# A change to a kernel

A Trainium2 kernel in Tile. Each change is traced through the code before it is run; then its result is given, and at the end why.

## The inputs

From the reference program:

~~~python
kernel_name = 'mk_xattn_ffn_d2_seqx_r4_85f874'
~~~

The reference program's inputs, by name, type and shape:

~~~text
x: float32 [8, 100, 512]
ctx_512: float32 [8, 361, 128]
L0_xattn_Wq: float32 [512, 512]
L0_xattn_Wkv_expand: float32 [1024, 128]
L0_xattn_Wout: float32 [512, 512]
L0_ffn_Wg: float32 [8, 512]
L0_ffn_W1: float32 [8, 352, 512]
L0_ffn_W2: float32 [8, 352, 512]
L0_ffn_W3: float32 [8, 512, 352]
L1_xattn_Wq: float32 [2048, 512]
L1_xattn_w_kc_q: float32 [16, 128, 384]
L1_xattn_w_kc_kv: float32 [16, 128, 128]
L1_xattn_W_qr: float32 [16, 384, 64]
L1_xattn_W_kr: float32 [16, 128, 64]
L1_xattn_Wo: float32 [512, 2048]
L1_ffn_w_gate_up: float32 [2816, 512]
L1_ffn_w_down: float32 [512, 1408]
~~~

## The kernel

This version passes the check below. Parts that the changes do not touch are left out, as marked.

~~~python
import math
from contextlib import ExitStack
import numpy as np
import concourse.bass as bass
import concourse.tile as tile
from concourse import mybir
from concourse.bass import ds, ts
from concourse.masks import make_identity
from concourse._compat import with_exitstack
F32 = mybir.dt.float32
BF16 = mybir.dt.bfloat16
I32 = mybir.dt.int32
AF = mybir.ActivationFunctionType
ALU = mybir.AluOpType
AX = mybir.AxisListType
P = 128
B, S, D = 8, 100, 512
N = B * S
L, DC = 361, 128
KC = D // P
NT = (N + P - 1) // P
ROWS = [min(P, N - t * P) for t in range(NT)]
HALF = N // 2
NH0, HD0 = 16, 32
NE, HE = 8, 352
CAP = 256
W = D + 4
NR = NT * P
HCH = [(0, 128), (128, 128), (256, 96)]
NH1, R1, CQ = 16, 64, 384
LC, LP = 3, 121
NI = 1408
OT, IT = 2 * NI // P, NI // P
LN_EPS = 1e-5
QMAX, QEPS = 127.0, 1e-8
RND = 1.5 * 2.0**23
NEG = -1e30
# ... lines 38 to 45 left out
):
    nc = tc.nc
    def open_pool(name, bufs=1, side="left"):
        guard = tc.tile_pool(name=name, bufs=bufs, side=side)
        pool = guard.__enter__()
        return pool, lambda: guard.__exit__(None, None, None)
    psum = ctx.enter_context(tc.tile_pool(name="psum", bufs=8, space=bass.MemoryType.PSUM))
    keep = ctx.enter_context(tc.tile_pool(name="keep", bufs=1))
    small = ctx.enter_context(tc.tile_pool(name="small", bufs=4))
    rows = ctx.enter_context(tc.tile_pool(name="rows", bufs=2))
    def bank(dtype=F32):
        cols = 512 if dtype == F32 else 1024
        return psum.tile([P, cols], dtype, tag="bank", name="bank")
    turn = [0]
    def evacuate(dst, src):
        turn[0] += 1
        if turn[0] % 2:
            nc.vector.tensor_copy(dst, src)
        else:
            nc.scalar.copy(dst, src)
    ident = keep.tile([P, P], F32, tag="ident", name="ident")
    make_identity(nc, ident)
    ident_bf = keep.tile([P, P], BF16, tag="ident_bf", name="ident_bf")
    nc.vector.tensor_copy(ident_bf, ident)
    ln_eps = keep.tile([P, 1], F32, tag="ln_eps", name="ln_eps")
    nc.vector.memset(ln_eps, LN_EPS)
    SB = NE * CAP // P
# ... lines 73 to 75 left out
    xs = [keep.tile([P, D], F32, tag=f"x{t}", name=f"x{t}") for t in range(NT)]
    def layernorm(t, xn=None):
        r = ROWS[t]
        stats = small.tile([P, 6], F32, tag="stats", name="stats")
        nc.vector.bn_stats(stats[:r], xs[t][:r])
        mv = small.tile([P, 2], F32, tag="mv", name="mv")
        nc.vector.bn_aggr(mv[:r], stats[:r])
        sd = small.tile([P, 1], F32, tag="sd", name="sd")
        nc.scalar.activation(sd[:r], mv[:r, 1:2], AF.Sqrt, bias=ln_eps[:r])
        rstd = small.tile([P, 1], F32, tag="rstd", name="rstd")
        nc.vector.reciprocal(rstd[:r], sd[:r])
        if xn is None:
            xn = rows.tile([P, D], F32, tag="xn", name="xn")
# ... lines 89 to 92 left out
    def layernorm_transposed(xnT):
        for t, r in enumerate(ROWS):
            xn = layernorm(t)
            pt = bank().rearrange("p (c q) -> p c q", c=KC)
            for c in range(KC):
                nc.tensor.transpose(pt[:, c, :r], xn[:r, ts(c, P)], ident[:r, :r])
            evacuate(xnT[:, :, ds(t * P, r)], pt[:, :, :r])
    def quantise(v, q, scale, tmp, r, n):
        amax = small.tile([P, 1], F32, tag="amax", name="amax")
        nc.vector.tensor_reduce(amax[:r], v, AX.X, ALU.max, apply_absolute_value=True)
        nc.vector.tensor_scalar(scale, amax[:r], 1.0 / QMAX, QEPS, ALU.mult, ALU.max)
        inv = small.tile([P, 1], F32, tag="inv", name="inv")
        nc.vector.reciprocal(inv[:r], scale)
        nc.vector.tensor_scalar(tmp, v, inv[:r], RND, ALU.mult, ALU.add)
        nc.vector.tensor_scalar(q, tmp, RND, None, ALU.subtract)
    def turn_by_dma(dst, q):
        nc.sync.dma_start_transpose(dst, q)
    fold, close_fold = open_pool("fold", side="right")
    ate, close_ate = open_pool("attn0_early", side="right")
    at, close_at = open_pool("attn0")
    atw, close_atw = open_pool("attn0w", bufs=2)
    zeros = at.tile([P, D], F32, tag="zeros", name="zeros")
    nc.gpsimd.memset(zeros, 0.0)
    nobody = at.tile([P, SB, W - D], F32, tag="nobody", name="nobody")
# ... lines 117 to 121 left out
    ctx0 = ate.tile([P, B, S], F32, tag="ctx0", name="ctx0")
    wkv_sb = ate.tile([P, 2 * D], F32, tag="wkv", name="wkv_sb")
    wq_sb = ate.tile([P, KC, D], F32, tag="wq", name="wq_sb")
    xnT = ate.tile([P, KC, N], F32, tag="xnT", name="xnT0")
    wout_sb = at.tile([P, KC, D], F32, tag="wout", name="wout_sb")
    def load_x(t):
        nc.sync.dma_start(xs[t][: ROWS[t]], x[ds(t * P, ROWS[t]), :])
# ... lines 129 to 147 left out
    mask = at.tile([S, 4, S], BF16, tag="mask", name="mask")
# ... lines 149 to 153 left out
    kT = at.tile([P, KC, N], F32, tag="kT", name="kT")
    oT = at.tile([P, KC, N], F32, tag="oT", name="oT")
    mv0 = at.tile([P, NT, 2], F32, tag="mv0", name="mv0")
    nc.gpsimd.memset(mv0, 1.0)
    sd0 = at.tile([P, NT], F32, tag="sd0", name="sd0")
    rstd0 = at.tile([P, NT], F32, tag="rstd0", name="rstd0")
    mvs = keep.tile([P, NT, 2], F32, tag="mvs", name="mvs")
# ... lines 161 to 165 left out
    def keys(h, o0=0, o1=KC):
        for o in range(o0, o1):
            pk = bank()
            nc.tensor.matmul(
                pk[:, :HALF], wkv_sb[:, ts(o, P)],
                ctx0[:, ds(h * 4, 4), :], start=True, stop=True,
            )
            nc.scalar.copy(kT[:, o, ts(h, HALF)], pk[:, :HALF])
    def token_stats(mvs, t0, t1):
        for t in range(t0, t1):
            r = ROWS[t]
            stats = small.tile([P, 6], F32, tag="stats", name="stats")
            nc.vector.bn_stats(stats[:r], xs[t][:r])
            nc.vector.bn_aggr(mvs[:r, t, :], stats[:r])
    def token_scales(mvs, sds, rstds, t0, t1):
        nc.scalar.activation(sds[:, t0:t1], mvs[:, t0:t1, 1], AF.Sqrt, bias=ln_eps)
        nc.vector.reciprocal(rstds[:, t0:t1], sds[:, t0:t1])
    def token_norm(t):
        r = ROWS[t]
        xn = ate.tile([P, D], F32, tag="xn0", name=f"xn0_{t}", bufs=NT)
        nc.vector.tensor_scalar(
            xn[:r], xs[t][:r], mv0[:r, t, 0:1], rstd0[:r, t : t + 1], ALU.subtract, ALU.mult
        )
        return xn
    def token_columns(t, xn):
        r = ROWS[t]
        pt = bank().rearrange("p (c q) -> p c q", c=KC)
        for c in range(KC):
            nc.tensor.transpose(pt[:, c, :r], xn[:r, ts(c, P)], ident[:r, :r])
        nc.scalar.copy(xnT[:, :, ds(t * P, r)], pt[:, :, :r])
    def queries0(b, n, parts=(0, 1)):
        per = 4 // n
        if parts[0] == 0:
            qT = atw.tile([P, KC, n * S], F32, tag=f"qT{n}", name=f"qT{b}")
# ... lines 200 to 215 left out
    def context_values(b):
        pv = bank()
        nc.tensor.matmul(pv[:S], ctx0[:, b, :], wkv_sb[:, D:], start=True, stop=True)
        v = atw.tile([S, D], F32, tag="v", name=f"v{b}", bufs=4)
        nc.scalar.copy(v, pv[:S])
        return v
    def attn0_scores(b, qT):
        sc = [bank() for _ in range(4)]
        for j in range(4):
            nc.tensor.matmul(
                sc[j][:S, : 4 * S], ident_bf[:S, :S], mask.rearrange("p g k -> p (g k)"),
                start=True, stop=False,
            )
        for g in range(4):
            for j in range(4):
                nc.tensor.matmul(
                    sc[j][:S, ts(g, S)],
                    qT[ds(32 * j, 32), g, :], kT[ds(32 * j, 32), g, ts(b, S)],
                    start=False, stop=(g == 3),
                )
        s = atw.tile([S, NH0, S], F32, tag="s", name=f"s{b}")
        mx = atw.tile([S, NH0], F32, tag="mx", name="mx")
        sm = atw.tile([S, NH0], F32, tag="sm", name="sm")
        return sc, s, mx, sm
    def less_max(sc, s, mx, j):
        rows4 = sc[j][:S, : 4 * S].rearrange("p (g k) -> p g k", g=4)
        nc.vector.tensor_reduce(mx[:, ts(j, 4)], rows4, AX.X, ALU.max)
        nc.vector.tensor_tensor(
            s[:, ts(j, 4), :], rows4,
            mx[:, ts(j, 4)].unsqueeze(2).to_broadcast([S, 4, S]), ALU.subtract,
        )
    def exponentials(s, half):
        nc.scalar.activation(s[:, ts(half, 8), :], s[:, ts(half, 8), :], AF.Exp)
    def shares(s, sm, half):
        part = s[:, ts(half, 8), :]
        nc.vector.tensor_reduce(sm[:, ts(half, 8)], part, AX.X, ALU.add)
        rs = atw.tile([S, 8], F32, tag="rs", name="rs")
        nc.vector.reciprocal(rs, sm[:, ts(half, 8)])
        nc.gpsimd.tensor_tensor(part, part, rs.unsqueeze(2).to_broadcast([S, 8, S]), ALU.mult)
    def weights_columns(s):
        pT = atw.tile([S, NH0, S], F32, tag="pT", name="pT")
        for j in range(4):
            pt = bank()
            for g in range(4):
                nc.tensor.transpose(pt[:S, ts(g, S)], s[:, 4 * j + g, :], ident[:S, :S])
            nc.scalar.copy(
                pT[:, ts(j, 4), :], pt[:S, : 4 * S].rearrange("p (g k) -> p g k", g=4)
            )
        return pT
    def attn0_values(b, v, pT):
        po = bank()
        for g in range(4):
            for j in range(4):
                nc.tensor.matmul(
                    po[ds(HD0 * j, HD0), ts(g, S)], v[:, ts(4 * g + j, HD0)],
                    pT[:, 4 * j + g, :], start=True, stop=True,
                )
        nc.scalar.copy(
            oT[:, :, ts(b, S)], po[:, : KC * S].rearrange("p (c q) -> p c q", c=KC)
        )
    QD = D // 4
    def project_part(t, po, lhs, rhs, chunks, c0, c1):
        r = ROWS[t]
        for c in range(c0, c1):
            if r == P:
                nc.tensor.matmul(
                    po[:, :D], lhs[:, c, ds(t * P, r)], rhs[:, c, :],
                    start=(c == 0), stop=(c == chunks - 1),
                )
                continue
            for j in range(4):
                nc.tensor.matmul(
                    po[ds(r * j, r), :QD], lhs[:, c, ds(t * P, r)], rhs[:, c, ts(j, QD)],
                    start=(c == 0), stop=(c == chunks - 1),
                )
    def project_add(t, po):
        r = ROWS[t]
        if r == P:
            nc.vector.tensor_tensor(xs[t], po[:, :D], xs[t], ALU.add)
            return
        for j in range(4):
            cols = xs[t][:r, ts(j, QD)]
            nc.vector.tensor_tensor(cols, po[ds(r * j, r), :QD], cols, ALU.add)
    def project_tile(t, lhs, rhs, chunks):
        po = bank()
        project_part(t, po, lhs, rhs, chunks, 0, chunks)
        project_add(t, po)
    queries_of, halves_of, soft, vals, xn0 = {}, {}, {}, {}, {}
    def first_norm(t0, t1):
        token_stats(mv0, t0, t1)
        token_scales(mv0, sd0, rstd0, t0, t1)
        for t in range(t0, t1):
            xn0[t] = token_norm(t)
    def take_values(*batches):
        for b in batches:
            vals[b] = context_values(b)
    def take_columns(*tiles):
        for t in tiles:
            token_columns(t, xn0.pop(t))
    def begin(b):
        soft[b] = attn0_scores(b, queries_of.pop(b))
        for j in range(2):
            less_max(*soft[b][:3], j)
    def first_half(b, between=lambda: None):
        _, s, mx, sm = soft[b]
        exponentials(s, 0)
        less_max(*soft[b][:3], 2)
        between()
        shares(s, sm, 0)
        less_max(*soft[b][:3], 3)
    def second_half(b, between=lambda: None):
        _, s, _, sm = soft[b]
        exponentials(s, 1)
        between()
        shares(s, sm, 1)
    def columns_of_weights(b):
        return weights_columns(soft.pop(b)[1])
    def finish_batch(b, pT):
        attn0_values(b, vals.pop(b), pT)
    for _ in range(2):
        nc.tensor.matmul(bank()[:, :384], zeros[:, :P], zeros[:, :384], start=True, stop=True)
# ... lines 337 to 357 left out
    for b in range(2, 6):
# ... lines 359 to 369 left out
        elif b == 5:
            queries0(6, 2, (1,))
            take_values(6, 7)
        else:
            take_columns(*{2: (4,), 4: (5, 6)}[b])
        if b < 4:
            project_tile(b - 2, oT, wout_sb, KC)
    close_ate()
    ew, close_ew = open_pool("ew", bufs=2, side="right")
    def load_expert(e):
        a = ew.tile([P, KC, HE], F32, tag="w1", name=f"w1_{e}")
        nc.sync.dma_start(a, w1[e].rearrange("(c p) h -> p c h", p=P))
        b = ew.tile([P, KC, HE], F32, tag="w2", name=f"w2_{e}")
        nc.sync.dma_start(b, w2[e].rearrange("(c p) h -> p c h", p=P))
        c = ew.tile([P, 3, D], F32, tag="w3", name=f"w3_{e}")
        for m, (m0, mr) in enumerate(HCH):
            nc.sync.dma_start(c[:mr, m, :], w3[e, ds(m0, mr), :])
        return a, b, c
    fw, close_fw = open_pool("fold_in", bufs=2, side="right")
    wqf = fold.tile([P, KC, NH1 * R1], F32, tag="wqf", name="wqf")
    gp, close_gp = open_pool("gate", side="right")
    GC = P // KC
    wg_sb = gp.tile([P, KC, GC], F32, tag="wg", name="wg_sb")
    nc.gpsimd.memset(wg_sb, 0.0)
    nc.sync.dma_start(wg_sb[:, :, :NE], wg.rearrange("(c p) e -> p c e", p=P))
    add_up = gp.tile([P, NE], F32, tag="add_up", name="add_up")
# ... lines 396 to 399 left out
    def gate_tile(tag, dtype=F32):
        return gp.tile([P, NT, NE], dtype, tag=tag, name=tag)
    def gate_col(tag, dtype=F32):
        return gp.tile([P, NT], dtype, tag=tag, name=tag)
# ... lines 404 to 408 left out
    before = gp.tile([P, P], BF16, tag="before", name="before")
# ... lines 410 to 414 left out
    ones_bf = gp.tile([P, P], BF16, tag="ones_bf", name="ones_bf")
    nc.gpsimd.memset(ones_bf, 1.0)
    spill = gp.tile([P, 2, NT], F32, tag="spill", name="spill")
# ... lines 418 to 421 left out
    x_all = gp.tile([P, NT, W], F32, tag="x_all", name="x_all")
# ... lines 423 to 442 left out
    def gate_norm(t):
        r = ROWS[t]
        nc.sync.dma_start(x_acc[ds(t * P, r), :], xs[t][:r])
        nc.vector.tensor_scalar(
            x_all[:r, t, :D], xs[t][:r], mvs[:r, t, 0:1], rstd_all[:r, t : t + 1],
            ALU.subtract, ALU.mult,
        )
    def gate_columns(t0, t1):
        xT = at.tile([P, KC, (t1 - t0) * P], F32, tag=f"gT{t0}", name=f"gT{t0}")
        for t in range(t0, t1):
# ... lines 453 to 457 left out
            if (t - t0) % 2:
                nc.vector.tensor_copy(dst, pt[:, :, :r])
            else:
                nc.scalar.copy(dst, pt[:, :, :r])
        return xT
    def gate_scores(t0, t1, xT):
        n = sum(ROWS[t0:t1])
        parts = at.tile([P, n], F32, tag=f"parts{t0}", name=f"parts{t0}")
# ... lines 466 to 486 left out
    def rank_choices(t0, t1):
# ... lines 488 to 491 left out
        def over_experts(a):
            return a[:, g].unsqueeze(2).to_broadcast([P, n, NE])
        s = score
        for k in range(2):
            m, top, hot = ms[k], tops[k], hots[k]
            nc.vector.tensor_reduce(m[:, g], s[:, g, :], AX.X, ALU.max)
            nc.vector.tensor_tensor(cand[:, g, :], s[:, g, :], over_experts(m), ALU.is_equal)
            nc.vector.tensor_tensor(cand[:, g, :], cand[:, g, :], rank[:, g, :], ALU.mult)
            nc.vector.tensor_reduce(top[:, g], cand[:, g, :], AX.X, ALU.max)
            nc.vector.tensor_tensor(hot[:, g, :], rank[:, g, :], over_experts(top), ALU.is_equal)
            if k == 1:
# ... lines 503 to 509 left out
        for r, c0, c1 in ((P, t0, full), (ROWS[-1], full, t1)):
            if c0 < c1:
                nc.vector.tensor_tensor(
                    both[:r, c0:c1, :], hots[0][:r, c0:c1, :], hots[1][:r, c0:c1, :], ALU.add
                )
        for t in range(max(t0, 1), t1):
            nc.vector.tensor_tensor(
                earlier[:, t, :], earlier[:, t - 1, :], both[:, t - 1, :], ALU.add
            )
        nc.vector.tensor_scalar(p1[:, g], p2[:, g], 1.0, None, ALU.add)
        nc.vector.reciprocal(p1[:, g], p1[:, g])
        nc.vector.tensor_tensor(p2[:, g], p2[:, g], p1[:, g], ALU.mult)
        nc.vector.tensor_tensor(x_all[:, g, D], p1[:, g], p2[:, g], ALU.subtract)
    def give_slots(t0, t1):
# ... lines 524 to 527 left out
        nc.tensor.matmul(
            pr[:, cols], before, both.rearrange(flat)[:, cols], start=True, stop=False
        )
        nc.tensor.matmul(
            pr[:, cols], ones_bf, earlier.rearrange(flat)[:, cols], start=False, stop=True
        )
        counts = pr[:, cols].rearrange("p (t e) -> p t e", e=NE)
# ... lines 535 to 545 left out
        for t in range(t0, t1):
            r = ROWS[t]
            for k in range(2):
                d = nc.gpsimd.indirect_dma_start(
                    out=x_slot,
                    out_offset=bass.IndirectOffsetOnAxis(ap=to_i[k][:r, t : t + 1], axis=0),
                    in_=x_all[:r, t, :], in_offset=None,
                )
                tc.declare_no_dep(
# ... lines 555 to 557 left out
    def fold_load(i):
        wq_p = fw.tile([P, 2, D], F32, tag="wq_p", name=f"wq_p{i}")
        nc.sync.dma_start(wq_p, wq1[ds(2 * i * P, 2 * P), :].rearrange("(j p) d -> p j d", p=P))
        kq_p = fw.tile([P, 2, CQ // P, P], F32, tag="kq_p", name=f"kq_p{i}")
        qr_p = fw.tile([P, 2, CQ // P, R1], F32, tag="qr_p", name=f"qr_p{i}")
        for j in range(2):
            nc.sync.dma_start(kq_p[:, j], wkcq[2 * i + j].rearrange("(c p) k -> p c k", p=P))
            nc.sync.dma_start(qr_p[:, j], wqr[2 * i + j].rearrange("(c p) r -> p c r", p=P))
        return i, wq_p, kq_p, qr_p
    def fold_first(i, wq_p, kq_p, qr_p):
        pa = bank()
        for j in range(2):
            for c in range(CQ // P):
                nc.tensor.matmul(
                    pa[:, ts(j, R1)], kq_p[:, j, c, :], qr_p[:, j, c, :],
                    start=(c == 0), stop=(c == CQ // P - 1),
                )
        a_p = fw.tile([P, 2 * R1], F32, tag="a_p", name=f"a_p{i}")
        nc.scalar.copy(a_p, pa[:, : 2 * R1])
        return i, wq_p, a_p
    def fold_second(i, wq_p, a_p):
        pb = bank()
        for j in range(2):
            nc.tensor.matmul(
                pb[ds(R1 * j, R1), :], a_p[:, ts(j, R1)], wq_p[:, j, :], start=True, stop=True
            )
        f_p = fw.tile([P, D], F32, tag="f_p", name=f"f_p{i}")
        nc.scalar.copy(f_p, pb)
        return i, f_p
    def fold_third(i, f_p):
        pt = bank()
        for c in range(KC):
            nc.tensor.transpose(pt[:, ts(c, P)], f_p[:, ts(c, P)], ident)
        nc.scalar.copy(wqf[:, :, ts(i, P)], pt.rearrange("p (c r) -> p c r", c=KC))
    def fold_pair(i):
        fold_third(*fold_second(*fold_first(*fold_load(i))))
    pairs_left = list(range(2, NH1 // 2))
    loaded = [fold_load(0), fold_load(1)]
    begin(6)
    po = bank()
    project_part(2, po, oT, wout_sb, KC, 0, 2)
    pT = columns_of_weights(5)
    first_half(6)
    finish_batch(5, pT)
    second_half(6, lambda: token_stats(mvs, 0, 1))
    project_part(2, po, oT, wout_sb, KC, 2, KC)
    project_add(2, po)
    begin(7)
    po = bank()
    project_part(3, po, oT, wout_sb, KC, 0, 2)
    pT = columns_of_weights(6)
    first_half(7)
    finish_batch(6, pT)
    second_half(7, lambda: token_stats(mvs, 1, 2))
    nc.scalar.activation(sd0[:, 0:1], ln_eps, AF.Sqrt)
    project_part(3, po, oT, wout_sb, KC, 2, KC)
    project_add(3, po)
    token_stats(mvs, 2, 4)
    token_scales(mvs, sd_all, rstd_all, 0, 4)
# ... lines 617 to 628 left out
    gate_scores(0, 5, xT)
    po = bank()
    project_part(5, po, oT, wout_sb, KC, 0, KC)
    rank_choices(0, 5)
    give_slots(0, 5)
    part = fold_first(*loaded.pop(0))
    project_add(5, po)
    token_stats(mvs, 5, 6)
    token_scales(mvs, sd_all, rstd_all, 5, 7)
# ... lines 638 to 643 left out
    gate_scores(5, 7, xT)
    part = fold_first(*loaded.pop(0))
    rank_choices(5, 7)
    give_slots(5, 7)
# ... lines 648 to 653 left out
    most = small.tile([P, 1], F32, tag="most", name="most")
    nc.vector.tensor_reduce(most, pn[:, :NE], AX.X, ALU.max)
    spilt = gp.tile([P, 1], I32, tag="spilt", name="spilt")
    nc.vector.tensor_scalar(spilt, most, float(CAP), None, ALU.is_gt)
    for n in range(2):
        loaded.append(fold_load(pairs_left.pop(0)))
    following = fold_first(*loaded.pop(0))
    fold_third(*part)
    fold_third(*fold_second(*following))
# ... lines 663 to 665 left out
    w1q = qw.tile([P, KC, 2 * NI], BF16, tag="w1q", name="w1q")
    w2q = qw.tile([P, IT, D], BF16, tag="w2q", name="w2q")
    sw = qw.tile([P, OT + KC], F32, tag="sw", name="sw")
    wkr_sb = qw.tile([P, NH1 // 2, DC], F32, tag="wkr", name="wkr_sb")
    cos_sb = qw.tile([LP, LC, DC], F32, tag="cos", name="cos_sb")
    sin_sb = qw.tile([LP, LC, DC], F32, tag="sin", name="sin_sb")
# ... lines 672 to 674 left out
    def load_gate_up(n):
        w = qin.tile([P, D], F32, tag="gu", name=f"gu{n}", bufs=GB)
        nc.sync.dma_start(w, wgu[ts(n, P), :])
        return n, w
    def load_down(n):
        w = qin.tile([P, NI], F32, tag="dn", name=f"dn{n}", bufs=1)
        nc.sync.dma_start(w, wdn[ts(n, P), :])
        return n, w
    def quantise_gate_up(n, w):
        q = qin.tile([P, D], BF16, tag="gu_q", name=f"gu_q{n}", bufs=GB)
        quantise(w, q, sw[:, n : n + 1], w, P, D)
        return n, q
    def turn_gate_up(n, q):
        turn_by_dma(w1q[:, :, ts(n, P)], q)
    def transpose_hidden(q, r, dst):
        for i0, cnt in ((0, 8), (8, IT - 8)):
            pt = bank(BF16).rearrange("p (c q) -> p c q", c=8)
            for i in range(cnt):
                nc.tensor.transpose(pt[:, i, :r], q[:r, ts(i0 + i, P)], ident_bf[:r, :r])
            evacuate(dst[:, ds(i0, cnt), :], pt[:, :cnt, :r])
    def quantise_down(n, w):
        q = qin.tile([P, NI], BF16, tag="dn_q", name=f"dn_q{n}", bufs=1)
        quantise(w, q, sw[:, OT + n : OT + n + 1], w, P, NI)
        return n, q
    def turn_down(n, q):
        turn_by_dma(w2q[:, :, ts(n, P)], q)
    qin, close_qin = open_pool("weights_in")
    slot_rows, close_slot_rows = open_pool("slot_rows", bufs=2)
    gate_up_left = list(range(OT))
    HC = CAP // P
    GB = 3
    gate_up_in = [load_gate_up(gate_up_left.pop(0)) for _ in range(GB)]
    down_in = load_down(0)
    def quantise_next():
        if gate_up_in:
            turn_gate_up(*quantise_gate_up(*gate_up_in.pop(0)))
            if gate_up_left:
                gate_up_in.append(load_gate_up(gate_up_left.pop(0)))
    for _ in range(GB):
        quantise_next()
    in_order.__exit__(None, None, None)
    spills = nc.values_load(spilt[0:1, 0:1], min_val=0, max_val=1)
    with tc.If(spills > 0, preferred_fallthrough_block=False):
        sp, close_sp = open_pool("spill", side="right")
        wts = sp.tile([P, NT, NE], F32, tag="wts", name="wts")
# ... lines 720 to 729 left out
        for e in range(NE):
            c3 = sp.tile([P, 3, D], F32, tag="sp3", name=f"sp3_{e}")
            for m, (m0, mr) in enumerate(HCH):
                nc.sync.dma_start(c3[:mr, m, :], w3[e, ds(m0, mr), :])
            for t, r in enumerate(ROWS):
# ... lines 735 to 739 left out
                xT = sp.tile([P, KC, P], F32, tag="spx", name=f"spx{e}_{t}")
                nc.scalar.copy(xT[:, :, :r], pt[:, :, :r])
                hT = sp.tile([P, 3, P], F32, tag="sph", name=f"sph{e}_{t}")
                for m, (m0, mr) in enumerate(HCH):
                    pw = bank()
                    for j, w in enumerate((w1, w2)):
                        a = sp.tile([P, KC, P], F32, tag=f"sp{j}", name=f"sp{j}_{e}_{t}_{m}")
# ... lines 747 to 754 left out
                    s = sp.tile([P, P], F32, tag="sps", name="sps")
# ... lines 756 to 767 left out
        row = sp.tile([P, NT], I32, tag="row", name="row")
        nc.gpsimd.iota(row, pattern=[[P, NT]], base=0, channel_multiplier=1)
        for t, r in enumerate(ROWS):
            nc.gpsimd.indirect_dma_start(
                out=x_acc, out_offset=bass.IndirectOffsetOnAxis(ap=row[:r, t : t + 1], axis=0),
                in_=xs[t][:r], in_offset=None, compute_op=ALU.add,
            )
        close_sp()
    close_gp()
    ff, close_ff = open_pool("ffn0")
    ffw, close_ffw = open_pool("ffn0w", bufs=2)
    def fetch(e):
        got = []
        for i in range(HC):
            xg = slot_rows.tile([P, W], F32, tag="row", name=f"xg{e}_{i}", bufs=4)
            d = nc.sync.dma_start(xg, x_slot[ds(1 + e * CAP + i * P, P), :])
            got.append((xg, d.ins))
        return got
    def choices(e, got):
        gates = []
        for i, (xg, _) in enumerate(got):
            one = ffw.tile([P, 1], F32, tag="one", name=f"one{e}_{i}", bufs=4)
            nc.vector.tensor_scalar(one, xg[:, D + 2 : D + 3], float(NE - e), None, ALU.is_equal)
            gate = ffw.tile([P, 1], F32, tag="gate", name=f"gate{e}_{i}", bufs=4)
            nc.vector.scalar_tensor_tensor(
                gate, xg[:, D : D + 1], one, xg[:, D + 1 : D + 2], ALU.mult, ALU.add
            )
            place = small.tile([P, 1], I32, tag="place", name=f"place{e}_{i}")
            nc.vector.tensor_copy(place, xg[:, D + 3 :])
            gates.append((gate, place))
        return gates
    def columns_of(e, got):
        xgT = ffw.tile([P, KC, CAP], F32, tag="xgT", name=f"xgT{e}")
        for i in range(HC):
            pt = bank().rearrange("p (c q) -> p c q", c=KC)
            for c in range(KC):
                nc.tensor.transpose(pt[:, c, :], got[i][0][:, ts(c, P)], ident)
            if i % 2:
                nc.vector.tensor_copy(xgT[:, :, ts(i, P)], pt)
            else:
                nc.scalar.copy(xgT[:, :, ts(i, P)], pt)
        return xgT
    wo_in = {}
    def load_wo(i0, n):
        for i in range(i0, i0 + n):
            m = i % 3
            if m < 2:
                w = ew.tile([P, KC, HE], F32, tag=f"w{m + 1}", name=f"wo{i}")
                w = w.rearrange("p c h -> p (c h)")
            else:
                w = ew.tile([P, 3, D], F32, tag="w3", name=f"wo{i}")
# ... lines 819 to 825 left out
    slots = {0: fetch(0), 1: fetch(1)}
# ... lines 827 to 834 left out
    for e in range(NE):
        w1_e, w2_e, w3_e = experts.pop(e)
        xgT = turned
        hT = ffw.tile([P, 3, CAP], F32, tag="hT", name=f"hT{e}")
        def gate_and_up(m):
            m0, mr = HCH[m]
            pw = bank()
            for j, w in enumerate((w1_e, w2_e)):
                for c in range(KC):
                    nc.tensor.matmul(
                        pw[:mr, ts(j, CAP)], w[:, c, ds(m0, mr)], xgT[:, c, :],
                        start=(c == 0), stop=(c == KC - 1),
                    )
            s = ffw.tile([P, CAP], F32, tag="silu", name="silu")
            nc.scalar.activation(s[:mr], pw[:mr, :CAP], AF.Silu)
            nc.vector.tensor_tensor(hT[:mr, m, :], s[:mr], pw[:mr, CAP:], ALU.mult)
        slots.pop(e)
        if e + 2 < NE:
            slots[e + 2] = fetch(e + 2)
        part = None
        gate_and_up(0)
        if loaded:
            part = fold_first(*loaded.pop(0))
            if pairs_left:
                loaded.append(fold_load(pairs_left.pop(0)))
        quantise_next()
        quantise_next()
# ... lines 862 to 870 left out
        if e + 2 < NE:
            experts[e + 2] = load_expert(e + 2)
        else:
            load_wo(3 * (e + 2 - NE), 3)
        if part:
# ... lines 876 to 879 left out
        py = [bank() for _ in range(HC)]
# ... lines 881 to 888 left out
        for i in range(HC):
            gate, place = gates[i]
            y = rows.tile([P, D], F32, tag="xn", name=f"y{e}_{i}")
            if i % 2:
                nc.vector.tensor_scalar(y, py[i], gate, None, ALU.mult)
            else:
                nc.scalar.activation(y, py[i], AF.Copy, scale=gate)
            d = nc.gpsimd.indirect_dma_start(
                out=x_acc, out_offset=bass.IndirectOffsetOnAxis(ap=place[:, 0:1], axis=0),
                in_=y, in_offset=None, compute_op=ALU.add,
            )
            tc.declare_no_dep(
                d.ins, group=f"expert{e}", reason="a token has one slot at most of an expert"
            )
            tc.add_to_no_dep_group(f"expert{e}", d.ins)
        gates = gates_next
    pt = bank()
    nc.tensor.transpose(pt[: OT + KC, :P], sw, ident)
    swT = ff.tile([OT + KC, P], F32, tag="swT", name="swT")
    nc.scalar.copy(swT, pt[: OT + KC, :P])
    nc.sync.dma_start(scale_row, swT)
    behind_slots.__exit__(None, None, None)
    close_ffw()
    close_ff()
    close_slot_rows()
    close_qin()
    for t, r in enumerate(ROWS):
        nc.sync.dma_start(xs[t][:r], x_acc[ds(t * P, r), :])
    vo, close_vo = open_pool("wvo")
    wvo = vo.tile([P, NH1, D], F32, tag="wvo", name="wvo")
    def value_weights(i):
        w = wo_in.pop(i)
        for j in range(2):
            pw = bank()
            nc.tensor.matmul(pw[:, :D], w[:, j, D:], w[:, j, :D], start=True, stop=True)
            if j or i > 5:
                nc.scalar.copy(wvo[:, 2 * i + j, :], pw[:, :D])
            else:
                nc.vector.tensor_copy(wvo[:, 2 * i + j, :], pw[:, :D])
        if i + 6 < NH1 // 2:
            load_wo(i + 6, 1)
    nc.scalar.activation(most, ln_eps, AF.Sqrt)
    for i in range(6):
        value_weights(i)
    normed = [layernorm(0)]
    value_weights(6)
    normed.append(layernorm(1))
    value_weights(7)
    close_fw()
    close_ew()
    a1, close_a1 = open_pool("attn1")
    kvp, close_kvp = open_pool("context", bufs=2)
    xp, close_xp = open_pool("attn1_x", bufs=2, side="right")
    ctxT = a1.tile([P, NH1, N], F32, tag="ctxT", name="ctxT")
    qr = ctxT[:, NH1 // 2 :, :]
    def context_rows(b):
        kv = kvp.tile([LP, LC, DC], F32, tag="kv", name=f"kv{b}", bufs=1)
        for c in range(LC):
            nc.sync.dma_start(kv[:, c, :], ctx_n[b, ds(c * (LP - 1), LP), :])
        rot = kvp.tile([LP, LC, DC], F32, tag="rot", name=f"rot{b}", bufs=1)
        half = DC // 2
        kvr = kvp.tile([LP, LC, DC], F32, tag="kvr", name=f"kvr{b}")
        return kvr, [
            lambda: nc.gpsimd.tensor_tensor(
                rot[:, :, :half], kv[:, :, half:], sin_sb[:, :, :half], ALU.mult
            ),
            lambda: nc.gpsimd.tensor_tensor(
                rot[:, :, half:], kv[:, :, :half], sin_sb[:, :, half:], ALU.mult
            ),
            lambda: nc.gpsimd.tensor_tensor(kvr, kv, cos_sb, ALU.mult),
            lambda: nc.gpsimd.tensor_tensor(kvr, kvr, rot, ALU.add),
        ]
    def context_columns(b, kvr):
        pt = bank()[:, : LC * LP].rearrange("p (c l) -> p c l", c=LC)
        for c in range(LC):
            nc.tensor.transpose(pt[:, c, :], kvr[:, c, :], ident[:LP, :LP])
        kvT = kvp.tile([P, L], F32, tag="kvT", name=f"kvT{b}")
        nc.scalar.copy(kvT[:, :LP], pt[:, 0, :])
        nc.vector.tensor_copy(
            kvT[:, LP:].rearrange("p (c l) -> p c l", c=LC - 1), pt[:, 1:, 1:]
        )
        return kvT
    def token_rows(t):
        r = ROWS[t]
        xn = normed.pop(0) if normed else layernorm(t)
        pt = bank().rearrange("p (c q) -> p c q", c=KC)
        for c in range(KC):
            nc.tensor.transpose(pt[:, c, :r], xn[:r, ts(c, P)], ident[:r, :r])
        xT = xp.tile([P, KC, P], F32, tag="xT", name=f"xT2_{t}")
        nc.scalar.copy(xT[:, :, :r], pt[:, :, :r])
        return xT
    xT_next = token_rows(0)
    for t, r in enumerate(ROWS):
        xT = xT_next
        for p0 in range(0, NH1 // 2, 4):
            pq = bank().rearrange("p (i q) -> p i q", i=4)
            for i in range(4):
                for c in range(KC):
                    nc.tensor.matmul(
                        pq[:, i, :r], wqf[:, c, ts(p0 + i, P)], xT[:, c, :r],
                        start=(c == 0), stop=(c == KC - 1),
                    )
            if p0 == 0 and t + 1 < NT:
                xT_next = token_rows(t + 1)
            evacuate(qr[:, ds(p0, 4), ds(t * P, r)], pq[:, :, :r])
    in_order.__exit__(None, None, None)
    kvr, steps = context_rows(0)
    for step in steps:
        step()
    kvT = context_columns(0, kvr)
    close_xp()
    close_fold()
    a1w, close_a1w = open_pool("attn1w", bufs=2)
    HP = NH1 // 2
    BROWS = NH1 * S
    BTILES = [(k, min(P, BROWS - k)) for k in range(0, BROWS, P)]
    VC = 4 * S
    def queries(b):
        qe = a1w.tile([P, 2, HP * S], F32, tag="qe", name=f"qe{b}")
        for half in range(2):
            pe = [bank(), bank()]
            for i in range(4):
                for par in range(2):
                    nc.tensor.matmul(
                        pe[par][:, ts(i, S)], wkr_sb[ds(R1 * par, R1), 4 * half + i, :],
                        qr[ds(R1 * par, R1), 4 * half + i, ts(b, S)], start=True, stop=True,
                    )
            nc.vector.tensor_copy(qe[:, 0, ts(half, VC)], pe[0][:, :VC])
            nc.scalar.copy(qe[:, 1, ts(half, VC)], pe[1][:, :VC])
        return qe.rearrange("p a q -> p (a q)")
    def scores(qe, kvT, k0, r, odd):
        ps = bank()
        nc.tensor.matmul(ps[:r, :L], qe[:, ds(k0, r)], kvT, start=True, stop=True)
        nm = small.tile([P, 1], F32, tag="nm", name="nm")
        nc.vector.tensor_reduce(nm[:r], ps[:r, :L], AX.X, ALU.max, negate=True)
        e = a1w.tile([P, L], F32, tag="e", name="e", bufs=4)
        sm = small.tile([P, 1], F32, tag="sm1", name="sm1")
        nc.scalar.activation(e[:r], ps[:r, :L], AF.Exp, bias=nm[:r], accum_out=sm[:r])
        rs = small.tile([P, 1], F32, tag="rs1", name="rs1")
        nc.vector.reciprocal(rs[:r], sm[:r])
        (nc.vector if odd else nc.gpsimd).tensor_scalar_mul(e[:r], e[:r], rs[:r])
        return e
    def weights_transposed(e, pT, k0, r):
        pt = bank()[:, : LC * P].rearrange("p (c q) -> p c q", c=LC)
        for c in range(LC):
            nc.tensor.transpose(pt[:LP, c, :r], e[:r, ds(c * (LP - 1), LP)], ident[:r, :r])
        evacuate(pT[:, :, ds(k0, r)], pt[:LP, :, :r])
    def values(b, j, kvr, pT):
        pc = bank()
        for c in range(LC):
            nc.tensor.matmul(
                pc[:, :VC], kvr[:, c, :], pT[:, c, ts(j, VC)], start=(c == 0), stop=(c == LC - 1)
            )
        evacuate(
            ctxT.rearrange("p (i a) q -> p i a q", a=2)[:, ts(j % 2, 4), j // 2, ts(b, S)],
            pc[:, :VC].rearrange("p (i q) -> p i q", i=4),
        )
    late, ready = [], []
    def drain(n):
        while len(late) > n:
            late.pop(0)()
    def behind(b, i, e, kvr, pT):
        k0, r = BTILES[i]
        weights_transposed(e, pT, k0, r)
        while ready:
            values(*ready.pop(0))
        for j in range(NH1 // 4):
            if k0 < (j + 1) * VC <= k0 + r:
                ready.append((b, j, kvr, pT))
    qe = queries(0)
    for b in range(B):
        more = b + 1 < B
        pT = a1w.tile([LP, LC, BROWS], F32, tag="pT", name=f"pT{b}")
        if more:
            kvr_next, steps = context_rows(b + 1)
        for i, (k0, r) in enumerate(BTILES):
            e = scores(qe, kvT, k0, r, i % 2)
            if more and i % 2 and steps:
                steps.pop(0)()
            late.append(lambda a=(b, i, e, kvr, pT): behind(*a))
            drain(3)
            if more and i == (8 if b else 2):
                qe_next = queries(b + 1)
            if more and i == 10:
                kvT_next = context_columns(b + 1, kvr_next)
        if more:
            qe, kvr, kvT = qe_next, kvr_next, kvT_next
    drain(0)
    values(*ready.pop(0))
    close_a1w()
    close_kvp()
    f2, close_f2 = open_pool("ffn1")
    f2w, close_f2w = open_pool("ffn1w", bufs=2)
    swb = f2.tile([P, (OT + KC) * P], F32, tag="swb", name="swb")
    nc.sync.dma_start(
        swb, scale_row.rearrange("n p -> (n p)").unsqueeze(0).to_broadcast([P, (OT + KC) * P])
    )
    def quantised_rows(t):
        r = ROWS[t]
        xn = layernorm(t)
        q = f2w.tile([P, D], BF16, tag="xq", name="xq")
        sx = small.tile([P, 1], F32, tag="sx", name="sx")
        quantise(xn[:r], q[:r], sx[:r], xn[:r], r, D)
        return sx, q
    def columns_of_rows(t, xq):
        r = ROWS[t]
        pt = bank(BF16).rearrange("p (c q) -> p c q", c=8)
        for c in range(KC):
            nc.tensor.transpose(pt[:, c, :r], xq[:r, ts(c, P)], ident_bf[:r, :r])
        xqT = f2w.tile([P, KC, P], BF16, tag="xqT", name="xqT")
        nc.scalar.copy(xqT[:, :, :r], pt[:, :KC, :r])
        return xqT
    def hidden(t, sx, xqT):
        r = ROWS[t]
        hid = f2w.tile([P, NI], F32, tag="hid", name="hid")
        for c0 in range(0, NI, 512):
            n = min(512, NI - c0)
            pg, pu = bank(), bank()
            for pw, off in ((pg, c0), (pu, NI + c0)):
                for c in range(KC):
                    nc.tensor.matmul(
                        pw[:r, :n], xqT[:, c, :r], w1q[:, c, ds(off, n)],
                        start=(c == 0), stop=(c == KC - 1),
                    )
            g = f2w.tile([P, 512], F32, tag="g", name="g")
            nc.vector.scalar_tensor_tensor(
                g[:r, :n], pg[:r, :n], sx[:r], swb[:r, ds(c0, n)], ALU.mult, ALU.mult
            )
            nc.scalar.activation(g[:r, :n], g[:r, :n], AF.Silu)
            u = f2w.tile([P, 512], F32, tag="u", name="u")
            nc.vector.scalar_tensor_tensor(
                u[:r, :n], pu[:r, :n], sx[:r], swb[:r, ds(NI + c0, n)], ALU.mult, ALU.mult
            )
            nc.gpsimd.tensor_tensor(hid[:r, ds(c0, n)], g[:r, :n], u[:r, :n], ALU.mult)
        q = f2w.tile([P, NI], BF16, tag="hq", name="hq")
        sh = small.tile([P, 1], F32, tag="sh", name="sh")
        quantise(hid[:r], q[:r], sh[:r], hid[:r], r, NI)
        return q, sh
    def columns_of_hidden(t, q):
        r = ROWS[t]
        hqT = f2w.tile([P, IT, P], BF16, tag="hqT", name="hqT", bufs=4)
        transpose_hidden(q, r, hqT[:, :, :r])
        return hqT
    def down(t, hqT, sh):
        r = ROWS[t]
        pd = bank()
        for i in range(IT):
            nc.tensor.matmul(
                pd[:r, :D], hqT[:, i, :r], w2q[:, i, :], start=(i == 0), stop=(i == IT - 1)
            )
        y = f2w.tile([P, D], F32, tag="y", name="y")
        nc.vector.scalar_tensor_tensor(
            y[:r], pd[:r, :D], sh[:r], swb[:r, OT * P :], ALU.mult, ALU.mult
        )
        nc.vector.tensor_tensor(y[:r], y[:r], xs[t][:r], ALU.add)
        nc.sync.dma_start(out[ds(t * P, r), :], y[:r])
    rows_q, hidden_q, hidden_T = {}, {}, []
    def finish(kept):
        while len(hidden_T) > kept:
            down(*hidden_T.pop(0))
    order = [NT - 1, *range(NT - 1)]
    for k in range(NT + 2):
        last = order[k - 1] if 1 <= k <= NT else None
        if k < NT:
            po = bank()
            lead = NH1 if k == 1 else 5
            project_part(order[k], po, ctxT, wvo, NH1, 0, lead)
        if k >= 2:
            t = order[k - 2]
            q, sh = hidden_q.pop(t)
            hidden_T.append((t, columns_of_hidden(t, q), sh))
        if k == NT:
            finish(2)
        if last is not None:
            sx, xq = rows_q.pop(last)
            xqT = columns_of_rows(last, xq)
            if k < NT:
                project_part(order[k], po, ctxT, wvo, NH1, lead, max(lead, 9))
            hidden_q[last] = hidden(last, sx, xqT)
        if k < NT:
            project_part(order[k], po, ctxT, wvo, NH1, lead if k == 0 else max(lead, 9), NH1)
            project_add(order[k], po)
            rows_q[order[k]] = quantised_rows(order[k])
        finish(3 if k < NT else 0)
    close_f2w()
    close_f2()
    close_a1()
    close_vo()
    close_qw()
def _rope_tables():
    f = np.float32
    inv_freq = (f(1.0) / f(10000.0) ** (np.arange(0, DC, 2, dtype=f) / f(DC))).astype(f)
    freqs = np.arange(L, dtype=f)[:, None] * inv_freq[None, :]
    sin = np.repeat(np.sin(freqs), 2, axis=-1).astype(f)
    cos = np.repeat(np.cos(freqs), 2, axis=-1).astype(f)
    sin[:, : DC // 2] *= -1
    tables = []
    for a in (cos, sin):
        chunks = np.stack([a[c * (LP - 1) : c * (LP - 1) + LP] for c in range(LC)], axis=1)
        chunks[0, 1:] = 0
        tables.append(np.ascontiguousarray(chunks))
    return tables
def kernel(**inputs):
    import concourse.bacc as bacc
    from concourse.bass_utils import run_bass_kernel_spmd
    a = {k: np.asarray(v) for k, v in inputs.items()}
    cos, sin = _rope_tables()
    ordered = [
        ("x", a["x"].reshape(N, D)),
        ("ctx_n", a["ctx_512"]),
        ("ctx_t", a["ctx_512"].transpose(2, 0, 1)),
        ("rope_cos", cos),
        ("rope_sin", sin),
        ("wq0", a["L0_xattn_Wq"].T),
        ("wkv0", a["L0_xattn_Wkv_expand"].T),
        ("wout0", a["L0_xattn_Wout"].T),
        ("wg", a["L0_ffn_Wg"].T),
        ("w1", a["L0_ffn_W1"].transpose(0, 2, 1)),
        ("w2", a["L0_ffn_W2"].transpose(0, 2, 1)),
        ("w3", a["L0_ffn_W3"].transpose(0, 2, 1)),
        ("wq1", a["L1_xattn_Wq"]),
        ("wkcq", a["L1_xattn_w_kc_q"].transpose(0, 2, 1)),
        ("wqr", a["L1_xattn_W_qr"]),
        ("wkr", a["L1_xattn_W_kr"].reshape(NH1 // 2, 2, DC, R1).transpose(1, 3, 0, 2).reshape(P, NH1 // 2, DC)),
        ("wkckv", a["L1_xattn_w_kc_kv"]),
        ("wo1", a["L1_xattn_Wo"].T),
        ("wgu", a["L1_ffn_w_gate_up"]),
        ("wdn", a["L1_ffn_w_down"]),
    ]
    nc = bacc.Bacc("TRN2", target_bir_lowering=False, num_devices=1)
    arrays, args = {}, []
    for name, v in ordered:
        v = np.ascontiguousarray(v)
        arrays[f"in_{name}"] = v
        args.append(
            nc.dram_tensor(f"in_{name}", v.shape, mybir.dt.from_np(v.dtype), kind="ExternalInput").ap()
        )
    out = nc.dram_tensor("out_y", (N, D), F32, kind="ExternalOutput").ap()
    with tile.TileContext(nc) as tc:
        tile_kernel(tc, *args, out)
    r = run_bass_kernel_spmd(nc, [arrays], core_ids=[0])
    return np.asarray(r.results[0]["out_y"]).reshape(B, S, D)
~~~

## The check

Each version is built for the chip and then run in the instruction-level simulator with its race detector on. The run must end, and the outputs must be finite and agree with the reference within bounds. A version can fail by a data race, a semaphore race, a deadlock, NaN or inf, wrong values, a read of memory that it has not written, or a refusal by the build. The simulator fills memory that was never written with NaN and refuses most reads of bytes that still belong to an earlier tile. Tile gives a tile its slot at its first write; tiles of one tag take their slots in the order in which the code first writes them, while other ready work may be reordered; a deadlock over slots is found when the kernel is built.

## Change 1, to the kernel above

~~~diff
--- before.py
+++ after.py
@@ -1092,10 +1092,13 @@
         return sx, q
     def columns_of_rows(t, xq):
         r = ROWS[t]
+        xqT = f2w.tile([P, KC, P], BF16, tag="xqT", name="xqT")
+        if t != order[-1]:
+            turn_by_dma(xqT[:, :, :r], xq[:r])
+            return xqT
         pt = bank(BF16).rearrange("p (c q) -> p c q", c=8)
         for c in range(KC):
             nc.tensor.transpose(pt[:, c, :r], xq[:r, ts(c, P)], ident_bf[:r, :r])
-        xqT = f2w.tile([P, KC, P], BF16, tag="xqT", name="xqT")
         nc.scalar.copy(xqT[:, :, :r], pt[:, :KC, :r])
         return xqT
     def hidden(t, sx, xqT):
@@ -1126,8 +1129,11 @@
         return q, sh
     def columns_of_hidden(t, q):
         r = ROWS[t]
-        hqT = f2w.tile([P, IT, P], BF16, tag="hqT", name="hqT", bufs=4)
-        transpose_hidden(q, r, hqT[:, :, :r])
+        hqT = f2w.tile([P, IT, P], BF16, tag="hqT", name="hqT", bufs=6)
+        if False:
+            turn_by_dma(hqT[:, :, :r], q[:r])
+        else:
+            transpose_hidden(q, r, hqT[:, :, :r])
         return hqT
     def down(t, hqT, sh):
         r = ROWS[t]
@@ -1149,27 +1155,31 @@
     order = [NT - 1, *range(NT - 1)]
     for k in range(NT + 2):
         last = order[k - 1] if 1 <= k <= NT else None
-        if k < NT:
-            po = bank()
-            lead = NH1 if k == 1 else 5
-            project_part(order[k], po, ctxT, wvo, NH1, 0, lead)
+        lead = NH1 if k == 1 else 11
+        if last is not None:
+            sx, xq = rows_q.pop(last)
+            if last != order[-1]:
+                xqT = columns_of_rows(last, xq)
         if k >= 2:
             t = order[k - 2]
             q, sh = hidden_q.pop(t)
-            hidden_T.append((t, columns_of_hidden(t, q), sh))
+            if t != order[-1]:
+                hidden_T.append((t, columns_of_hidden(t, q), sh))
+        if k < NT:
+            po = bank()
+            project_part(order[k], po, ctxT, wvo, NH1, 0, lead)
         if k == NT:
             finish(2)
+            xqT = columns_of_rows(last, xq)
         if last is not None:
-            sx, xq = rows_q.pop(last)
-            xqT = columns_of_rows(last, xq)
-            if k < NT:
-                project_part(order[k], po, ctxT, wvo, NH1, lead, max(lead, 9))
             hidden_q[last] = hidden(last, sx, xqT)
         if k < NT:
-            project_part(order[k], po, ctxT, wvo, NH1, lead if k == 0 else max(lead, 9), NH1)
+            project_part(order[k], po, ctxT, wvo, NH1, lead, NH1)
             project_add(order[k], po)
             rows_q[order[k]] = quantised_rows(order[k])
-        finish(3 if k < NT else 0)
+        if k == NT + 1:
+            hidden_T.append((order[-1], columns_of_hidden(order[-1], q), sh))
+        finish(4 if k < NT else 0)
     close_f2w()
     close_f2()
     close_a1()
~~~

### Trace

1. Diff, in order.
 - `columns_of_rows`: `xqT` (pool `f2w`, tag "xqT", bufs 2, bf16 [128, 4, 128]) is now made first. For t != `order[-1]` it is filled by `turn_by_dma`, with no PSUM bank.
 - `columns_of_hidden`: tag "hqT" goes from 4 to 6 slots. The `if False` branch is dead, so `transpose_hidden` still runs.
 - Main loop: row and hidden columns move ahead of `project_part`, and `lead` becomes 11 (16 at k == 1). The split at 9 goes. Tile `order[-1]` is handled separately at k == NT and k == NT + 1. `finish` keeps 4 instead of 3.

2. Constants. N = 800, so NT = 7, ROWS = six of 128 and one of 32, and `order` = [6, 0, 1, 2, 3, 4, 5]. k runs 0..8 and `order[-1]` is 5.

3. DMA transpose operands. For t = 6 the source is `xq[:32]`, [32, 512] bf16, and the target is `xqT[:, :, :32]`, [128, 4, 32]. The Trainium skill's DMA page asks for a 2-byte dtype, a partition dim that is a multiple of 16, an SBUF target, 32-byte alignment, and SP or ACT as issuer. 32 rows is 2 x 16, the chunk step is 256 bytes, and the issuer is `nc.sync`. For 128 rows the shape equals that of `turn_by_dma(w1q[:, :, ts(n, P)], q)`. All transposes come from `nc.sync`, so there is one stream. Source rows past r are not read, and matmuls read only `xqT[:, c, :r]`. Nothing wrong is found here.

4. Is each accumulation complete? k = 0: chunks 0..10, then 11..15. k = 1: 0..15, then an empty range. k = 2..6: 0..10, then 11..15. `start` falls on c = 0 and `stop` on c = 15 each time. Between the parts `po` keeps its own bank while `hidden` uses others. The sums are complete.

5. Are Python names right at the tail? k = 7: `last` = 5, `rows_q.pop(5)`, columns postponed. t = 4 is appended with its own `q, sh`. `finish(2)` runs, then `xqT = columns_of_rows(last, xq)` takes the PE path, and `hidden(5)` follows. `finish(0)` empties the list. k = 8: `last` is None and t = 5, so `q, sh` come from `hidden_q.pop(5)`. `hidden_T.append((order[-1], ...))` uses them and `finish(0)` stores the rows. All seven tiles are written once.

6. "hqT" slots. At most five are live before a `down`, against 6 slots. Space: one slot is 11 * 128 * 2 = 2816 bytes, so two more are 5632 bytes per partition. The growth is small, and no total is formed.

7. "xq" and "hq", 2 slots each. `xq` written at k is read at k + 1 before the next quantised rows. `hq` of one tile is read by `columns_of_hidden` at the next k, ahead of the next `hidden`. Two slots suffice.

8. What else lives from `hidden` to `down`? `sh = small.tile([P, 1], F32, tag="sh", name="sh")`, with `small` opened as `bufs=4`. The diff raises only "hqT". Its first write is in `quantise`: `nc.vector.tensor_scalar(scale, amax[:r], 1.0 / QMAX, ...)`. Its last read is `pd[:r, :D], sh[:r], swb[...]` in `down`.
 First writes: k = 1 sh(6), k = 2 sh(0), k = 3 sh(1), k = 4 sh(2), k = 5 sh(3). The fifth needs the slot of sh(6), so `down(6)` must have read it.

9. Where is `down(6)` in the new code? At the end of k = 5 `hidden_T` is [6, 0, 1, 2], length 4, and `finish(4)` does nothing. At k = 6 tile 3 is appended, length 5, and only the closing `finish(4)` calls `down(6)`.

10. Late in code order is not yet a cycle, since ready work may be reordered. The old code already had five against four: its `finish(3)` called `down(6)` at the end of k = 5, after sh(3) in the text. Between sh(3) and that `pd = bank()` stood the rest of `project_part` on an existing `po`, `project_add`, and `quantised_rows(4)`, none of which takes a bank. So the bank of `down(6)` was next in its tag right after the banks of `hidden(3)`, which are written before sh(3). `down(6)` could be scheduled ahead of the blocked write.

11. Does that escape survive? In the new k = 6, before `down(6)`, the "bank" tag is taken by `columns_of_hidden(3, q)` (two banks in `transpose_hidden`), by `po`, and by the `pg`/`pu` pairs of `hidden(4)`. Tiles of one tag are first written in code order, so `pd` of `down(6)` follows all of these.
 The first write of the first `transpose_hidden` bank reads hq(3). hq(3) is written by `tensor_scalar(q, tmp, RND, ...)`, after `tmp`, which uses `inv`, made by `nc.vector.reciprocal(inv[:r], scale)`, and `scale` is sh(3).

12. The chain closes:
 - sh(3) waits for release of sh(6).
 - The release waits for the read in `down(6)`.
 - That read waits for matmuls into `pd`.
 - `pd` may be first written only after the transpose bank of tile 3.
 - That bank waits for hq(3), hence for sh(3).
 Eight physical banks do not help, because the obstacle is the order within the tag. No reordering of ready work breaks the loop, since each link is a data dependency, a slot release, or the first-write order.

13. Remaining tags. "sx" is written at k and last read at k + 1, within 4 slots. "y" is written and stored inside `down`. "xqT" is consumed within its own trip. "amax" and "inv" are short-lived.

14. Partly omitted helpers (`layernorm` among them) do not touch the "sh" tag in the tail as far as the printed calls show, and the chain uses printed lines only.

15. Weighing. The transposes, sums and tail bookkeeping hold. The fifth "sh" tile against four slots, with bank order now placing tile 3's transposes ahead of `down(6)`, is a cycle on every schedule. It should be met when the kernel is built, before any value is computed. The forecast is a slot deadlock.

Verdict before the run: it deadlocks (chance of passing: 4 in 100).

### Result

The version deadlocked.

~~~text
DeadlockException: Deadlock detected!
Tile sh_9393 (needed by I-9396, InstTensorScalarPtr from kernel.py::103) is waiting for a slot of tag 'sh' (without tag= or offset=, a tile's tag is its name) of pool 'small' (bufs=4); all of that tag's slots are held by sh_8946, sh_9054, sh_9167, sh_9280.
If the tiles on a line above must be live at the same time, raise bufs= for their tag or give some of them another tag.
  line 1237, in kernel: with tile.TileContext(nc) as tc:
~~~

## Trying a fix

Steps 8 to 12 found it: the message's `sh_9393` is the sh(3) of step 12, and `sh_8946`, `sh_9054`, `sh_9167`, `sh_9280` are sh(6), sh(0), sh(1), sh(2), filling `bufs=4`. At k = 6 six scales precede `down(6)`, so a repair must supply six slots.

~~~diff
--- before.py
+++ after.py
@@ -1125,5 +1125,5 @@
             nc.gpsimd.tensor_tensor(hid[:r, ds(c0, n)], g[:r, :n], u[:r, :n], ALU.mult)
         q = f2w.tile([P, NI], BF16, tag="hq", name="hq")
-        sh = small.tile([P, 1], F32, tag="sh", name="sh")
+        sh = f2w.tile([P, 1], F32, tag="sh", name="sh", bufs=6)
         quantise(hid[:r], q[:r], sh[:r], hid[:r], r, NI)
         return q, sh
~~~

Scales of tiles 6, 0, 1, 2, 3 and 4 get own slots; the seventh, at k = 7, follows `down(6)` in the code. Placing the tag in `f2w` costs at most 192 bytes there and leaves the long-lived `small` no larger, where attention storage is likely tight. `hqT` also has six slots. The remaining risk is a second fault hidden by the deadlock, such as the 32-row DMA transpose, which looks legal. Chance of passing: 86 in 100.

The patched version passed the check.

The pass confirms that six slots of `sh` in `f2w` remove the deadlock, and that the DMA row transposes and new tail run in the simulator; the patched version was not run on a chip. It cures the fault for the check and adds no order, at the price of SBUF. "must supply six slots" is too strong: the printed lines do not rule out five. An earlier `finish` would give up part of the change.

## Why change 1 failed

The deciding rule is the check's stated one: tiles of one tag are first written in code order, so a consumer's own tile can be held behind work that waits for that consumer. The kernel before the change also made one `sh` tile more than it had slots, but its `finish(3 if k < NT else 0)` placed `pd` ahead of the next trip's bank requests, so the release could run first.

On a chip. The build stops while the instructions are being ordered, so no program exists and nothing reaches a chip.

The trace in hindsight. Steps 8 to 12 hold and carry the verdict. The message confirms the tag, the pool and the holders; the "bank" link is traced from the code, as the message does not list it. Step 13 calls "amax" and "inv" short-lived and misses that the order of "inv" gives a second way to close the cycle: `inv` of the rows of tile 4 follows `inv` of `hidden(3)`, and `hidden(4)` needs those rows. The patched version keeps the DMA row transposes, the new `lead` and the tail bookkeeping, and its pass supports steps 3 to 5 in the simulator. The left-out part of `layernorm` carries no weight in the chain.

To carry over. When a change defers a consumer by one more trip, count every tile carried to it, small scale tiles included, and not only the tag whose `bufs` was raised. Where the count exceeds the slots, check whether the releasing consumer's own tiles now come behind work that needs the blocked tile.
